# A change to a kernel

A Trainium2 kernel in raw Bass. Each change is traced through the code before it is run; then its result is given, and at the end why.

## The inputs

From the reference program:

~~~python
kernel_name = 'mk_conv_preact_d2_conv_nchw256_r2_e0f8a0'
~~~

The reference program's inputs, by name, type and shape:

~~~text
x: float32 [4, 128, 32, 32]
L0_conv_w_off: float32 [27, 128, 3, 3]
L0_conv_b_off: float32 [27]
L0_conv_weight: float32 [128, 128, 3, 3]
L0_conv_bias: float32 [128]
L0_conv_gamma: float32 [128]
L0_conv_beta: float32 [128]
L1_conv_w1: float32 [128, 128, 3, 3]
L1_conv_gamma1: float32 [128]
L1_conv_beta1: float32 [128]
L1_conv_w2: float32 [128, 128, 3, 3]
L1_conv_gamma2: float32 [128]
L1_conv_beta2: float32 [128]
~~~

## The kernel

This version passes the check below. Parts that the changes do not touch are left out, as marked.

~~~python
from contextlib import ExitStack
import concourse.bass as bass
from concourse import mybir
F32 = mybir.dt.float32
F32R = mybir.dt.float32r
I32 = mybir.dt.int32
ALU = mybir.AluOpType
ACT = mybir.ActivationFunctionType
AX = mybir.AxisListType
B, C, H, W = 4, 128, 32, 32
P = 128
K = 3
TAPS = K * K
HW = H * W
OFFC = 3 * TAPS
GRP = 32
EPS = 1e-5
BIG = 512
FOLDS = 4
REACH = 2
WR, WC = 6, 19
KW = WR * WC
HALF = W // 2
COL0 = (0, W - WC)
PAIRS = (H + K - 1) // 2
CH = (PAIRS + 1) // 2
CHUNKS = B * CH
HAT = TAPS * (WR + WC)
HATS = 4
PATCHES = 4
STACK = 3 * GRP
VSLOTS = 18
WROWS = 8
WGRPS = H // WROWS
SPECULATED = 3
RING = 2
ROWS = H + 2
PW = W + 2
TR = P // W
NT = HW // P
TILES = B * NT
def build(nc, x, w_off, b_off, wd, bias, gamma, beta, w1, g1, be1, w2, g2, be2, out):
# ... lines 43 to 45 left out
    xt = nc.dram_tensor("xt", ((B * (H + K) + K) * W, 2 * P), F32).ap()
    xt_rows = xt.rearrange("(r w) c -> r w c", w=W)
    with ExitStack() as ctx:
        def sb(name, shape, dt=F32, of=None):
            return (of or ctx).enter_context(nc.sbuf_tensor(name, shape, dt))
        def sem(name):
            return ctx.enter_context(nc.semaphore(name))
# ... lines 53 to 70 left out
        zpad = sb("zpad", [K * W, 2 * P])
        ident = sb("ident", [P, P])
        g32 = sb("g32", [P, P])
        g16 = sb("g16", [P, P])
        ones = sb("ones", [P, P])
# ... lines 76 to 121 left out
        PS = ctx.enter_context(nc.psum_tensor("PS", [P, 2 * B, BIG], F32))
        OFF_PS = [PS[0:STACK, 4 + m, :] for m in range(4)]
        OM_PS = [PS[:, 4 + m, 0:4 * STACK].rearrange("p (j y c) -> p j y c", j=4, y=K) for m in range(4)]
        T_PS = [PS[:, 2 * m:2 * m + 2, :].rearrange("p a (k c) -> p (a k) c", c=P) for m in range(2)]
        S_PAIR = [PS[0:KW, u, :].rearrange("p (t n) -> p t n", n=P // 2) for u in range(2)]
        S_LAST = PS[0:KW, 2, 0:P]
        WD_PS = [PS[:, m, 0:K * P] for m in (6, 2, 3)]
        V_PS = [PS[:, 3 + 2 * u:5 + 2 * u, 0:2 * TAPS * HALF] for u in range(2)]
        O_PS = PS[:, 7, 0:WROWS * W]
        Q_PS = PS[:, 2, P:P + K * P]
        FZ_PS = [PS[:, m, 0:P] for m in range(2)]
        FO_PS = [PS[:, 2 + m, 0:P] for m in range(2)]
# ... lines 134 to 139 left out
        gn_in, gn_mean, gn_dev, gn_msq, gn_var, gn_std, gn_ok = (
            sem(n) for n in ("gn_in", "gn_mean", "gn_dev", "gn_msq", "gn_var", "gn_std", "gn_ok"))
# ... lines 142 to 166 left out
        POOL_CHUNKS = 3
        ACT_STORES = (4, 6)
        v_bias, v_gamma, v_beta, v_g1, v_be1, v_g2, v_be2 = (vec[:, i:i + 1] for i in range(7))
        def order(n, b):
            return {GN0: min(b, 2), GN8: 3 + 2 * b, GN1: 4 + 2 * b, BN1: 3 + 2 * B, BN2: 4 + 2 * B}[n]
        IN_LOOP = [(n, b) for b in range(B - 1) for n in (GN8, GN1) if (n, b) != (GN1, B - 2)]
        def images(n, b):
            return slice(b, B if n == GN0 and b == 2 else b + 1)
        def group_sums(n, b):
            at = images(n, b)
            if n == GN0:
                return PS[:, 7, at], PS[:, 7, B + at.start:B + at.stop]
            bank, col = (2, P) if (n, b) in IN_LOOP else (7, 0)
            col += 4 * (2 * b + (n == GN1))
            return PS[:, bank, col:col + 1], PS[:, bank, col + 2:col + 3]
        def scale_of(n, b):
            return nsm[:, n, 8, b:b + 1]
        def shift_of(n, b):
            return nsm[:, n, 9, b:b + 1]
        def inner(img, b):
            r = b % RING * ROWS + 1
            return img[:, r:r + H, 1:1 + W]
        def plain(b):
            return xb[:, b, :]
        def chunk(m, n):
            return m[:, n // 2, (n % 2) * BIG:(n % 2 + 1) * BIG]
        def ychunk(n):
            return plain(n // 2)[:, (n % 2) * BIG:(n % 2 + 1) * BIG]
        def chunk_rows(img, n):
            r = n // 2 % RING * ROWS + 1 + (n % 2) * (H // 2)
            return img[:, r:r + H // 2, 1:1 + W]
        def square(a):
            return a.rearrange("p (h w) -> p h w", w=W)
        def pixels(b):
            r = (K + b * (H + K)) * W
            return xt[r:r + HW, :].rearrange("(k p) c -> p k c", p=P)
        def pairs(n):
            return 1 if n % CH == CH - 1 else 2
        def pair_no(n, u):
            return n // CH * PAIRS + 2 * (n % CH) + u
        def pairs_through(n):
            return pair_no(n, pairs(n) - 1) + 1
        def patches_through(n):
            return sum(16 * 2 * pairs(m) for m in range(n % PATCHES, n + 1, PATCHES))
        def taps_at(n, u):
            s = 4 * (n % CH) + 2 * u
            return (K, TAPS) if s == 0 else (0, 2 * K) if s == H else (0, TAPS)
        def by_pair(m, n):
            return m[:, n % 2, :].rearrange("k (u t p) -> k u t p", u=2, t=TAPS)
        def first_taps(n):
            return min(TAPS - 1, taps_at(n, pairs(n) - 1)[1])
        def om_at(n, ch):
            at = (n % CH) * GRP + ch + 2 * K
            m = omr[:, n // CH, :, :, :].rearrange("p y j c -> p (y j c)")[:, at:at + K * (CH * GRP - K)]
            return m.rearrange("p (y c) -> p y c", y=K)[:, :, 0:K]
        def hat_rows(n):
            return hat[:, n % HATS, 0:TAPS * WR]
        def hat_cols(n):
            return hat[:, n % HATS, TAPS * WR:HAT]
# ... lines 226 to 240 left out
        TAP_ORDER = [[K + 1] + [k for k in range(TAPS) if k != K + 1], [k for k in range(TAPS) if k != K + 1] + [K + 1]]
        def tap_rows(h, k):
            return (1 if (h, k // K) == (0, 0) else 0), H // 2 - (1 if (h, k // K) == (1, K - 1) else 0)
        def tap_out(m, h, k):
            r0, r1 = tap_rows(h, k)
            return square(m)[:, r0:r1, :]
        def tap_in(img, b, h, k):
            r0, r1 = tap_rows(h, k)
            r = b % RING * ROWS + h * (H // 2) + k // K
            return img[:, r + r0:r + r1, k % K:k % K + W]
        PIECES = ((8, 7), (6, 5, 4), (3, 2), (1, 0))
        def piece_at(n, place):
            m = 2 * n + place - 5
            b, r = m // (2 * CH), m % (2 * CH)
            return (b, r // 4, r % 4) if 0 <= b < B and r < 4 * WGRPS else None
        def ends_in(n):
            p = piece_at(n, 0)
            return p[0:2] if p and p[2] == len(PIECES) - 1 else None
        PIECES_SPECULATED = sum(piece_at(n, place) is not None for n in range(SPECULATED) for place in range(2))
        assert PIECES_SPECULATED == 1
        TERN = SPECULATED
        TURNS = [TERN + m for m in (11, 12, 13, 14, 15, 20)]
        woff_sum = PS[:, 0, 0:TAPS * OFFC].rearrange("p (y x o) -> p x y o", y=K, x=K)
        def woff_part(lo):
            return woffT[:, lo, :, :].rearrange("p x (y g) -> p x y g", y=K)[:, :, :, 0:OFFC]
        block = ctx.enter_context(nc.Block())
        @block.sync
        def _(sp):
            for h in range(2):
                sp.dma_start(chunk(xs, h), chunk(x_v, h)).then_inc(x_half[h], 16)
            for b in range(1, B):
                sp.dma_start(xs[:, b, :], x_v[:, b, :]).then_inc(x_in[b], 16)
            sp.dma_start(wraw[0][:, :], w1.rearrange(flat)).then_inc(w1_in, 16)
            sp.dma_start(wraw[1][:, :], w2.rearrange(flat)).then_inc(w2_in, 16)
            for i, v in enumerate((bias, gamma, beta, g1, be1, g2, be2)):
                sp.dma_start(vec[:, i:i + 1], v.rearrange("(c a) -> c a", a=1)).then_inc(vec_in, 16)
            sp.wait_ge(pads, 11)
            for b in range(B + 1):
                r = b * (H + K) * W
                sp.dma_start(xt[r:r + K * W, :], zpad[:, :]).then_inc(zpad_out, 16)
            def store_pixels(b):
                sp.wait_ge(xtlo_ok, b + 1)
                sp.dma_start(pixels(b), xtt[:, b % 2, :, :, :].rearrange("p k a c -> p k (a c)").bitcast(F32)).then_inc(xt_out[b], 16)
            def replicate(b):
                sp.wait_ge(mask_ok, b + 1)
                for ky in range(1, K):
                    for src, dst, j in ((0, ky * GRP, 0), (P - ky * GRP, 0, 1)):
                        n = P - ky * GRP if j == 0 else ky * GRP
                        sp.dma_start(omr[dst:dst + n, b, K - 1 - ky, j:j + H // 4, :],
                                     omr[src:src + n, b, K - 1, 0:H // 4, :]).then_inc(rep_in[b], 16)
            def fetch_patches(n):
                b = n // CH
                if n % CH == 0:
                    sp.wait_ge(xt_out[b], 16)
                if n >= PATCHES:
                    sp.wait_ge(v_mm, pairs_through(n - PATCHES))
                    sp.wait_ge(patch_in[n % PATCHES], patches_through(n - PATCHES))
                for m in range(2 * pairs(n)):
                    r, c = b * (H + K) + 4 * (n % CH) + 2 * (m // 2), COL0[m % 2]
                    sp.dma_start(patch[:, n % PATCHES, m, :, :].rearrange("p a c -> p (a c)").bitcast(F32),
                                 xt_rows[r:r + WR, c:c + WC, :]).then_inc(patch_in[n % PATCHES], 16)
            store_pixels(0)
            replicate(0)
            sp.wait_ge(zpad_out, 16 * (B + 1))
            store_pixels(1)
            fetch_patches(0)
            fetch_patches(1)
            store_pixels(2)
            replicate(1)
            fetch_patches(2)
            store_pixels(3)
            fetch_patches(3)
            for n in range(PATCHES, CHUNKS):
                fetch_patches(n)
                if n - PATCHES in (0, 1):
                    replicate(2 + n - PATCHES)
            for n in range(CHUNKS - PATCHES, CHUNKS):
                sp.wait_ge(patch_in[n % PATCHES], patches_through(n))
            for n in range(2 * B):
                if n not in ACT_STORES:
                    sp.wait_ge(out_ok[n], 1)
                    sp.dma_start(chunk(out_v, n), ychunk(n)).then_inc(out_done, 16)
            sp.wait_ge(out_done, 16 * 2 * B)
        @block.gpsimd
        def _(pool):
            g = nc.gpsimd
            g.memset(ident[:, :], 1.0).then_inc(gps, 1)
            g.memset(g32[:, :], 0.25).then_inc(gps, 1)
            g.memset(g16[:, :], 0.125).then_inc(gps, 1)
            g.iota(ci[:, 0:1], [[0, 1]], base=0, channel_multiplier=1).then_inc(tabs, 1)
            g.iota(coli[:, :], [[-1, K], [1, WC]], base=1, channel_multiplier=0).then_inc(tabs, 1)
            g.iota(rowi[:, :], [[1, WR]], base=-2, channel_multiplier=0).then_inc(tabs, 1)
            pool.wait_ge(gps, 3)
            g.affine_select(out=ident[:, :], in_=ident[:, :], compare_op=ALU.is_equal, fill=0.0, base=0,
                            pattern=[[-1, P]], channel_multiplier=1).then_inc(consts, 1)
            for m, n in ((g32, 4), (g16, 8)):
                v = m[:, :].rearrange("p (g n) -> p g n", n=n)
                g.affine_select(out=v, in_=v, compare_op=ALU.is_ge, fill=0.0, base=0,
                                pattern=[[-n, P // n], [0, n]], channel_multiplier=1).then_inc(gps, 1)
            pool.wait_ge(gps, 5)
            for m, n in ((g32, 4), (g16, 8)):
                v = m[:, :].rearrange("p (g n) -> p g n", n=n)
                g.affine_select(out=v, in_=v, compare_op=ALU.is_ge, fill=0.0, base=n - 1,
                                pattern=[[n, P // n], [0, n]], channel_multiplier=-1).then_inc(consts, 1)
            for img in (xhi, xlo):
                m = img[:, :, :].bitcast(F32)
                by_image = m.rearrange("p (b r) w -> p b r w", b=RING)
                for border in (by_image[:, :, 0, :], by_image[:, :, ROWS - 1, :], by_image[:, :, 1:ROWS - 1, 0:PW:PW - 1]):
                    g.memset(border, 0.0).then_inc(pads, 1)
            for border in (omr[:, :, :, 0:CH:CH - 1, :].rearrange("p b y j c -> p (b y) j c"), omc[:, :, 0:W],
                           omc[:, :, (H + 1) * W:ROWS * W], omr[:, :, K - 1, 1:CH - 1, OFFC:GRP], zpad[:, :]):
                g.memset(border, 0.0).then_inc(pads, 1)
            g.memset(ones[:, :], 1.0).then_inc(consts, 1)
            g.iota(bxi[:, :], [[0, K], [1, K]], base=-1, channel_multiplier=0).then_inc(consts, 1)
            g.iota(colw[:, :], [[1, W]], base=0, channel_multiplier=0).then_inc(consts, 1)
            g.iota(byi[:, :], [[TR, NT], [1, K], [0, K], [1, TR]], base=-1, channel_multiplier=0).then_inc(consts, 1)
            def fold_weights(i, level):
                n = C * TAPS >> level + 1
                if level == 0:
                    pool.wait_ge((w1_in, w2_in)[i], 16)
                else:
                    pool.wait_ge(tern_fold, FOLDS * i + level)
                src = fold[i] if level else wraw[i]
                g.tensor_tensor(fold[i][:, 0:n], src[:, 0:n], src[:, n:2 * n], ALU.add).then_inc(tern_fold, 1)
            def low_parts(b):
                pool.wait_ge(xn_ok, 1) if b == 0 else pool.wait_ge(xn_late, b - 1)
                pool.wait_ge(xhi_ok, b + 1)
                g.tensor_tensor(inner(xlo, b), square(plain(b)), inner(xhi, b), ALU.subtract).then_inc(xlo_pool, 1)
            low_parts(0)
            low_parts(2)
            def distances(n):
                if n == 0:
                    pool.wait_ge(tab_ok, 2)
                if n % CH == 0:
                    pool.wait_ge(rep_in[n // CH], 64)
                if n >= HATS:
                    pool.wait_ge(vt_ok, n - HATS + 1)
                g.tensor_tensor(hat_rows(n).rearrange("p (y x r) -> p y x r", y=K, x=K),
                                om_at(n, 0).unsqueeze(3).to_broadcast([P, K, K, WR]),
                                rtab[:, :].unsqueeze(1).unsqueeze(1).to_broadcast([P, K, K, WR]), ALU.subtract).then_inc(hat_d, 1)
                g.tensor_tensor(hat_cols(n).rearrange("p (y x j) -> p y x j", y=K, x=K),
                                om_at(n, TAPS).unsqueeze(3).to_broadcast([P, K, K, WC]),
                                ctab[:, :, :].unsqueeze(1).to_broadcast([P, K, K, WC]), ALU.subtract).then_inc(hat_d, 1)
            def outer(n):
                pool.wait_ge(hat_d, 2 * n + 2)
                pool.wait_ge(hat_ok, n + 1)
                if n >= 2:
                    pool.wait_ge(vt_ok, n - 1)
                g.tensor_tensor(rowm[:, n % 2, :, :].rearrange("p (y x) r -> p y x r", y=K),
                                hat_rows(n).rearrange("p (y x r) -> p y x r", y=K, x=K),
                                om_at(n, 2 * TAPS).unsqueeze(3).to_broadcast([P, K, K, WR]), ALU.mult).then_inc(rowm_ok, 1)
                pool.wait_ge(rowm_ok, n + 1)
                if n >= 2:
                    pool.wait_ge(s_mm, 3 * (n - 1))
                g.tensor_tensor(vt[:, n % 2, :, :].rearrange("p t (r j) -> p t r j", r=WR),
                                rowm[:, n % 2, :, :].unsqueeze(3).to_broadcast([P, TAPS, WR, WC]),
                                hat_cols(n).rearrange("p (t j) -> p t j", t=TAPS).unsqueeze(2)
                                .to_broadcast([P, TAPS, WR, WC]), ALU.mult).then_inc(vt_ok, 1)
            def add_y(b, h):
                pool.wait_ge(y_norm, b + 1)
                g.tensor_tensor(chunk(xs, 2 * b + h), chunk(xs, 2 * b + h), ychunk(2 * b + h), ALU.add).then_inc(x1_ok, 1)
            for n in range(-5, CHUNKS):
                if 0 <= n + 3 < CHUNKS:
                    outer(n + 3)
                if n + 5 < CHUNKS:
                    distances(n + 5)
                if n == -4:
                    for level in range(FOLDS):
                        fold_weights(0, level)
                if 0 <= n < FOLDS:
                    fold_weights(1, n)
                if n >= CH and n % CH in (7, 8):
                    add_y(n // CH - 1, n % CH - 7)
            for n in range(POOL_CHUNKS):
                pool.wait_ge(f_relu, n + 1)
                g.tensor_tensor(ychunk(n), ychunk(n), chunk(xs, n), ALU.add).then_inc(out_ok[n], 1)
        @block.tensor
        def _(pe):
            t = nc.tensor
            pe.wait_ge(consts, 3)
            pe.wait_ge(woff_in, 16)
            v = woff_raw[:, :].rearrange("o (c k) -> o k c", k=TAPS)
            for k in range(TAPS):
                last = t.transpose(PS[:, 0, k * OFFC:(k + 1) * OFFC], v[:, k, :], ident[0:OFFC, 0:OFFC])
            last.then_inc(woff_t, 1)
            def turn_deformable(m):
                if m == 0:
                    pe.wait_ge(wd_in, 16)
                v = wd_raw[:, :].rearrange("o (c k) -> o k c", k=TAPS)
                for k in range(K * m, K * m + K):
                    last = t.transpose(WD_PS[m][:, (k % K) * P:(k % K + 1) * P], v[:, k, :], ident[:, :])
                last.then_inc(wd_t, 1)
            def group_mean(n, b):
                pe.wait_ge(gn_in, order(n, b) + 1)
                t.matmul(group_sums(n, b)[0], (g16 if n == GN8 else g32)[:, :], mv[:, n, images(n, b), 0],
                         start=True, stop=True).then_inc(gn_mean, 1)
            def group_square(n, b):
                pe.wait_ge(gn_dev, order(n, b) + 1)
                t.matmul(group_sums(n, b)[1], (g16 if n == GN8 else g32)[:, :], nsm[:, n, 1, images(n, b)],
                         start=True, stop=True).then_inc(gn_msq, 1)
            group_mean(GN0, 0)
            group_square(GN0, 0)
            for m in range(K):
                turn_deformable(m)
            def turn_image(b):
                if b < 2:
                    pe.wait_ge(xn_ok, b + 1)
                else:
                    pe.wait_ge(xn_late, b - 1)
                    pe.wait_ge(xtlo_ok, b - 1)
                if b == 1:
                    pe.wait_ge(wd_ok, K)
                for k in range(NT):
                    last = t.transpose(T_PS[b % 2][:, k, :], plain(b)[:, k * P:(k + 1) * P], ident[:, :])
                last.then_inc(xt_mm, 1)
            def offset_part(b, h, part):
                if (b, h, part) == (0, 0, 0):
                    pe.wait_ge(xhi_top, 1)
                elif not part:
                    pe.wait_ge(xhi_ok, b + 1)
                elif b in (0, 2):
                    pe.wait_ge(xlo_pool, b // 2 + 1)
                else:
                    pe.wait_ge(xlo_ok, b // 2 + 1)
                if (b, h) == (1, 0):
                    pe.wait_ge(wd_ok, 1)
                if (b, h) == (1, 1):
                    pe.wait_ge(gn_var, order(GN0, 2) + 1)
                if b >= 2:
                    pe.wait_ge(off_sum, 2 * b + h - 3)
                r = b % RING * ROWS + 1 + h * (H // 2)
                for kx, lo in PASSES[part]:
                    last = t.matmul(OFF_PS[(2 * b + h) % 4], woffT[:, lo, kx, :], (xhi, xlo)[part][:, r:r + H // 2, kx:kx + W],
                                    start=(part, lo, kx) == (0, 0, 0), stop=(part, kx) == (1, K - 1))
                    for sums, n, at in SUMS.get((b, h, part), ()):
                        if (kx, lo) == at:
                            sums(GN0, n)
                if part:
                    last.then_inc(off_mm, 1)
            PASSES = [[(kx, lo) for lo in range(2) for kx in range(K)], [(kx, 0) for kx in range(K)]]
            def turn_offsets(b):
                if b == 0:
                    pe.wait_ge(pads, 11)
                pe.wait_ge(off_tail, 2 * b + 2)
                for step in range(K):
                    if step:
                        pe.wait_ge(off_t, 2 * (K * b + step))
                    for j in range(4):
                        for half in range(2):
                            ky = (step + half) % K
                            at = slice(ky * GRP, ky * GRP + GRP)
                            r = 4 * (4 * half + j) + ky
                            ins = t.transpose(OM_PS[(2 * b + half) % 4][:, j, ky, :], omc[at, b % 2, r * W:r * W + P], ident[at, at])
                            if j == 3:
                                ins.then_inc(off_t, 1)
            SUMS = {(0, 0, 0): ((group_mean, 1, (2, 0)), (group_square, 1, (1, 1))),
                    (1, 0, 0): ((group_mean, 2, (0, 0)), (group_square, 2, (2, 1)))}
            def offset_conv(b, h):
                for part in range(2):
                    offset_part(b, h, part)
            pe.wait_ge(woff_ok, 1)
            pe.wait_ge(pads, 6)
            for part in range(2):
                for h in range(2):
                    offset_part(0, h, part)
            turn_image(0)
            offset_part(1, 0, 0)
            turn_offsets(0)
            offset_part(1, 0, 1)
            turn_image(1)
            offset_conv(1, 1)
            turn_image(2)
            offset_conv(2, 0)
            turn_offsets(1)
            turn_image(3)
            offset_conv(2, 1)
            offset_conv(3, 0)
            def turn_pairs_out(n):
                pe.wait_ge(vt_ok, n + 1)
                if n:
                    pe.wait_ge(slo_ok, 3 * n - 1)
                else:
                    pe.wait_ge(xtlo_ok, B)
                for tap in range(first_taps(n)):
                    for u in range(pairs(n)):
                        at = slice(u * P // 2, (u + 1) * P // 2)
                        ins = t.transpose(S_PAIR[u][:, tap, :], vt[at, n % 2, tap, :], ident[at, at])
                        if tap == first_taps(n) - 1:
                            ins.then_inc(s_mm, 1 if pairs(n) == 2 else 3)
            def turn_last_out(n):
                if pairs(n) == 2:
                    if n:
                        pe.wait_ge(slo_ok, 3 * n)
                    t.transpose(S_LAST, vt[:, n % 2, TAPS - 1, :], ident[:, :]).then_inc(s_mm, 1)
            def sample(n, u):
                if u >= pairs(n):
                    return
                pe.wait_ge(slo_ok, 3 * n + 3)
                pe.wait_ge(patch_in[n % PATCHES], patches_through(n))
                before = [p for p in range(n) if pairs(p) > u]
                if before:
                    pe.wait_ge(vlo_ok, pair_no(before[-1], u) + 1)
                elif n == 0:
                    pe.wait_ge(off_sum, 2 * B - 2 + 2 * u)
                hi, lo = (by_pair(m, n)[:, u, :, :].rearrange("k t (q w) -> k q t w", q=2) for m in (shi, slo))
                t0, t1 = taps_at(n, u)
                for e in range(2):
                    m = 2 * u + e
                    at = (slice(None), slice(None), slice(t0, t1), slice(e * HALF, (e + 1) * HALF))
                    v = V_PS[u][:, e, :].rearrange("c (q t w) -> c q t w", q=2, t=TAPS)[:, :, t0:t1, :]
                    t.matmul(v, patch[:, n % PATCHES, m, 0, :], hi[at], start=True, stop=False)
                    t.matmul(v, patch[:, n % PATCHES, m, 0, :], lo[at], start=False, stop=False)
                    last = t.matmul(v, patch[:, n % PATCHES, m, 1, :], hi[at], start=False, stop=True)
                last.then_inc(v_mm, 1)
            def combine(b, k, piece):
                if piece == 0:
                    pe.wait_ge(vlo_ok, pair_no(CH * b + 2 * k + 1, 1) + 1)
                    if (b, k) != (0, 0):
                        pe.wait_ge(y_ok, WGRPS * b + k)
                if piece == 1:
                    pe.wait_ge(vlo_ok, pair_no(CH * b + 2 * k + 2, 0) + 1)
                for tap in PIECES[piece]:
                    ky, kx = K - 1 - tap // K, tap % K
                    s = (WROWS * k + ky) % 16
                    hi, lo = (m[:, s:s + WROWS, tap, :] for m in (vhi, vlo))
                    w = K * ky + kx
                    t.matmul(O_PS, wdhi[:, w, :], hi, start=(tap == TAPS - 1), stop=False)
                    t.matmul(O_PS, wdhi[:, w, :], lo, start=False, stop=False)
                    last = t.matmul(O_PS, wdlo[:, w, :], hi, start=False, stop=(tap == 0))
                last.then_inc(o_mm, 1)
            def far_turn():
                pe.wait_ge(far_in, 1)
                t.transpose(PS[0:1, 2, P:2 * P], far[:, B:B + 1], ident[:, :]).then_inc(far_t, 1)
            def tern_sums(step):
                if step == 0:
                    pe.wait_ge(tern_in, 1)
                    t.transpose(Q_PS[0:6, 0:P], tw[:, 0:6], ident[:, :]).then_inc(tern_tr, 1)
                else:
                    pe.wait_ge(tern_rd, 1)
                    t.matmul(Q_PS[:, P:P + 12], ones[0:6, :], tw[0:6, 8:20], start=True, stop=True).then_inc(tern_bc, 1)
            def turn_ternary(i):
                pe.wait_ge(tern_ok, i // K + 1)
                if i:
                    pe.wait_ge(q_ok, i)
                v = wraw[i // K][:, :].rearrange("o (c k) -> o k c", k=TAPS)
                for k in range(K):
                    last = t.transpose(Q_PS[:, k * P:(k + 1) * P], v[:, i % K * K + k, :], ident[:, :])
                last.then_inc(q_t, 1)
            def beside(n):
                if n == 1:
                    far_turn()
                    return far_ok, 1
                if n == TERN + 5:
                    tern_sums(0)
                    return tern_rd, 1
                if n == TERN + 6:
                    tern_sums(1)
                    return tern_th, 1
                if n in TURNS:
                    turn_ternary(TURNS.index(n))
                    return q_ok, TURNS.index(n) + 1
                for b in range(B - 1):
                    for m, first in ((GN8, CH * (b + 1) + 3), (GN1, CH * (b + 2) + 1)):
                        if (m, b) in IN_LOOP and n == first:
                            group_mean(m, b)
                            return gn_dev, order(m, b) + 1
                        if (m, b) in IN_LOOP and n == first + 1:
                            group_square(m, b)
                            return gn_var, order(m, b) + 1
                return None
            def slot(n):
                if n >= 0:
                    sample(n, 0)
                if n == 0:
                    turn_offsets(B - 1)
                    turn_pairs_out(n + 2)
                    turn_last_out(n + 2)
                if piece_at(n, 0):
                    combine(*piece_at(n, 0))
                if n >= 0:
                    sample(n, 1)
                used = None
                if n > 0 and n + 1 < CHUNKS:
                    pe.wait_ge(slo_ok, 3 * n + 6)
                    used = beside(n)
                if n and n + 2 < CHUNKS:
                    turn_pairs_out(n + 2)
                if piece_at(n, 1):
                    combine(*piece_at(n, 1))
                if n and n + 2 < CHUNKS:
                    if used:
                        pe.wait_ge(*used)
                    turn_last_out(n + 2)
            def conv_part(q, b, h, part, done):
                src, ready = ((xhi, xhi_ok), (xlo, xlo_ok))[part] if done is c1_mm else ((xhi, r1hi_ok), (xlo, r1lo_ok))[part]
                pe.wait_ge(ready, (B, 2)[part] + b + 1 if done is c1_mm else 2 * b + h + 1 + (h == 0))
                for i, k in enumerate(TAP_ORDER[part]):
                    last = t.matmul(tap_out(PS[:, 2 * b + h, :], h, k), q[:, k, :], tap_in(src, b, h, k),
                                    start=(i == 0 and part == 0), stop=(i == TAPS - 1 and part == 1))
                if part:
                    last.then_inc(done, 1)
            def convolutions():
                between = {(0, 0): [(group_mean, GN1, B - 2)],
# ... lines 644 to 674 left out
            with pe.Else():
                t.matmul(O_PS, wdhi[:, 0, :], vhi[:, 0:WROWS, TAPS - 1, :], start=False, stop=True).then_inc(o_mm, 1)
                pe.wait_ge(shi_ok, 3 * (SPECULATED + 2))
                pe.wait_ge(vt_ok, SPECULATED + 4)
# ... lines 679 to 682 left out
                for b in range(B):
                    with pe.Fori(0, TAPS) as k:
                        it = b * TAPS + k
                        for j in range(NT):
# ... lines 687 to 689 left out
                            win = [xwin[:, part, j % 2, :, :].rearrange("p r w -> p (r w)") for part in range(2)]
                            t.matmul(FZ_PS[j % 2], win[0], n(wdhi), start=True, stop=False)
                            t.matmul(FZ_PS[j % 2], win[1], n(wdhi), start=False, stop=False)
                            t.matmul(FZ_PS[j % 2], win[0], n(wdlo), start=False, stop=True).then_inc(f_zmm, 1)
                        for pt in range(NT):
                            pe.wait_ge(f_z, (it + 1) * NT + 2)
# ... lines 696 to 715 left out
        def _(act):
# ... lines 717 to 725 left out
            def root(n, b):
                if n in (GN8, GN1):
                    act.wait_ge(gn_var, order(n, b) + 1)
                    a.activation(nsm[:, n, 3, images(n, b)], nsm[:, n, 2, images(n, b)], ACT.Sqrt).then_inc(gn_std, 1)
                    return
                if n in (BN1, BN2):
                    act.wait_ge(gn_in, order(n, b) + 1)
                    var = mv[:, n, 0:1, 1]
                else:
                    act.wait_ge(gn_msq, order(n, b) + 1)
                    var = group_sums(n, b)[1]
                a.activation(nsm[:, n, 3, images(n, b)], var, ACT.Sqrt, bias=eps[:, 0:1]).then_inc(gn_std, 1)
            def heads(n, b):
                act.wait_ge(gn_ok, order(n, b) + 1)
                if b >= RING:
                    act.wait_ge(off_mm if n == GN0 else c1_mm, 2 * (b - RING) + 2)
                parts = ((0, H // 2 + 1, xhi_top), (H // 2 + 1, H, xhi_ok)) if (n, b) == (GN0, 0) else ((0, H, xhi_ok),)
                for r0, r1, done in parts:
                    a.activation(inner(xhi, b)[:, r0:r1, :], square(xs[:, b, :])[:, r0:r1, :], ACT.Identity,
                                 bias=shift_of(n, b), scale=scale_of(n, b)).then_inc(done, 1)
            def whole(n, b):
                a.activation(plain(b), xs[:, b, :], ACT.Identity, bias=shift_of(n, b),
                             scale=scale_of(n, b)).then_inc(xn_ok, 1)
            def normalise_y(b):
                act.wait_ge(gn_ok, order(GN8, b) + 1)
                a.activation(plain(b), plain(b), ACT.Identity, bias=shift_of(GN8, b),
                             scale=scale_of(GN8, b)).then_inc(y_norm, 1)
            def tail(n):
                act.wait_ge(off_mm, n + 1)
                b, h = n // 2, n % 2
                if n == 0:
                    act.wait_ge(boff_in, 16)
                if b >= 2 and h == 0:
                    act.wait_ge(off_t, 2 * K * (b - 1))
                a.activation(omc[:, b % 2, (1 + h * (H // 2)) * W:(1 + (h + 1) * (H // 2)) * W], OFF_PS[n % 4],
                             ACT.Identity, bias=boffc[:, 0:1]).then_inc(off_tail, 1)
            def pixels_hi(b):
                act.wait_ge(xt_mm, b + 1)
                if b >= 2:
                    act.wait_ge(xt_out[b - 2], 16)
                a.activation(xtt[:, b % 2, :, 0, :], T_PS[b % 2], ACT.Copy).then_inc(xthi_ok, 1)
            def masks(b):
                act.wait_ge(off_sum, 2 * b + 2)
                v = omr[:, b, K - 1, 0:H // 4, 2 * TAPS:OFFC]
                a.activation(v, v, ACT.Sigmoid).then_inc(mask_ok, 1)
            def hats(n):
                v = hat[:, n % HATS, :]
                act.wait_ge(hat_d, 2 * n + 2)
                a.activation(v, v, ACT.Abs).then_inc(hat_a, 1)
                act.wait_ge(hat_a, n + 1)
                a.activation(v, v, ACT.Relu, scale=-1.0, bias=1.0).then_inc(hat_ok, 1)
            def weights_hi(n):
                act.wait_ge(s_mm, 3 * n + pairs(n) + (pairs(n) == 1) * 2)
                if n >= 2:
                    act.wait_ge(v_mm, pairs_through(n - 2))
                for u in range(pairs(n)):
                    a.activation(by_pair(shi, n)[:, u, 0:first_taps(n), :], S_PAIR[u][:, 0:first_taps(n), :],
                                 ACT.Copy).then_inc(shi_ok, 1 if pairs(n) == 2 else 3)
                if pairs(n) == 2:
                    act.wait_ge(s_mm, 3 * n + 3)
                    a.activation(by_pair(shi, n)[:, :, TAPS - 1, :], S_LAST.rearrange("k (u p) -> k u p", u=2),
                                 ACT.Copy).then_inc(shi_ok, 1)
            def sampled_hi(n, u):
                if u >= pairs(n):
                    return
                act.wait_ge(v_mm, pair_no(n, u) + 1)
                for src, places in v_parts(n, u):
                    last = a.activation(places(vhi), src, ACT.Copy)
                last.then_inc(vhi_ok, 1)
            def output(b, k):
                if k == 0:
                    act.wait_ge(xt_mm, b + 1)
                act.wait_ge(o_mm, len(PIECES) * (WGRPS * b + k + 1))
                a.activation(plain(b)[:, k * WROWS * W:(k + 1) * WROWS * W], O_PS, ACT.Identity, bias=v_bias).then_inc(y_ok, 1)
            def centre_weights(i):
                act.wait_ge(tern_th, 1)
                a.activation(wraw[i][:, :], wraw[i][:, :], ACT.Identity, bias=tw[:, 36 + i:37 + i]).then_inc(tern_c, 1)
            def copy_weights(i):
                act.wait_ge(q_t, i + 1)
                a.activation((q1, q2)[i // K][:, i % K * K:i % K * K + K, :],
                             Q_PS.rearrange("p (k o) -> p k o", k=K), ACT.Copy).then_inc(q_ok, 1)
# ... lines 807 to 836 left out
            def finish():
# ... lines 838 to 847 left out
                for n, hi in [(1, 1), (0, 1), (1, 0)] + [(n, hi) for n in range(2, 2 * B) for hi in (1, 0)]:
                    if (n, hi) == (0, 1):
                        act.wait_ge(r1_first, 1)
                    if hi and n // 2 >= RING:
                        act.wait_ge(c2_mm, 2 * (n // 2 - RING) + 2)
                    dst, src, done = ((chunk(r1, n), PS[:, n, :], r1_ok), (chunk_rows(xhi, n), square(PS[:, n, :]), r1hi_ok))[hi]
                    a.activation(dst, src, ACT.Relu, bias=shift_of(BN1, 0), scale=scale_of(BN1, 0)).then_inc(done, 1)
                root(BN2, 0)
# ... lines 856 to 862 left out
            def deformable_hi(m):
                act.wait_ge(wd_t, m + 1)
                a.activation(wdhi[:, K * m:K * m + K, :], WD_PS[m].rearrange("p (k o) -> p k o", k=K),
                             ACT.Copy).then_inc(wd_hi, 1)
# ... lines 867 to 953 left out
        def _(dve):
            d = nc.vector
            steps = [0]
            def link(ins):
                steps[0] += 1
                ins.then_inc(dch, 1)
                dve.wait_ge(dch, steps[0])
# ... lines 961 to 964 left out
            def small(n, b):
                return [nsm[:, n, i, images(n, b)] for i in range(10)]
            def square_plus(out, a_, c_, scratch):
                if a_.shape[-1] == 1:
                    return d.scalar_tensor_tensor(out=out, in0=a_, scalar=a_, in1=c_, op0=ALU.mult, op1=ALU.add)
                link(d.tensor_tensor(scratch, a_, a_, ALU.mult))
                return d.tensor_tensor(out, scratch, c_, ALU.add)
            def deviation(n, b):
                s = small(n, b)
                dve.wait_ge(gn_mean, order(n, b) + 1)
                d.tensor_scalar(s[4], group_sums(n, b)[0], -1.0, None, ALU.mult)
                link(d.tensor_tensor(s[0], mv[:, n, images(n, b), 0], group_sums(n, b)[0], ALU.subtract))
                square_plus(s[1], s[0], mv[:, n, images(n, b), 1], s[3]).then_inc(gn_dev, 1)
            def variance(n, b):
                s = small(n, b)
                if n in (BN1, BN2):
                    dve.wait_ge(gn_in, order(n, b) + 1)
                    d.tensor_scalar(s[4], mv[:, n, 0:1, 0], -1.0, None, ALU.mult)
                    d.tensor_scalar(s[7], mv[:, n, 0:1, 1], EPS, -0.5, ALU.add, ALU.mult).then_inc(gn_var, 1)
                elif n != GN0:
                    dve.wait_ge(gn_msq, order(n, b) + 1)
                    d.tensor_scalar(s[2], group_sums(n, b)[1], EPS, None, ALU.add)
                    d.tensor_scalar(s[7], group_sums(n, b)[1], EPS, -0.5, ALU.add, ALU.mult).then_inc(gn_var, 1)
# ... lines 988 to 1009 left out
            def half_stats(n, b, h):
                src = xs[:, b, :] if n != GN8 else plain(b)
                return d.bn_stats(st[:, n, 2 * b + h, :], src[:, h * BIG:(h + 1) * BIG])
            def image_stats(n, b, last=True, halves=(0, 1)):
                for h in halves:
                    if (n, b) == (GN0, 0):
                        dve.wait_ge(x_half[h], 16)
                    ins = half_stats(n, b, h)
                link(ins)
                ins = d.bn_aggr(mv[:, n, b, :], st[:, n, 2 * b:2 * b + 2, :])
                if last:
                    ins.then_inc(gn_in, 1)
            def stats_x1(b):
                dve.wait_ge(x1_ok, 2 * b + 2)
                image_stats(GN1, b)
            def tails(n, b):
                dve.wait_ge(xhi_ok, (B if n == GN1 else 0) + b + 1)
                dve.wait_ge(xn_late, b - 1) if (n, b) == (GN0, B - 1) else dve.wait_ge(xn_ok, (2 if n == GN1 else 0) + b + 1)
                d.tensor_tensor(inner(xlo, b), square(plain(b)), inner(xhi, b), ALU.subtract).then_inc(xlo_ok, 1)
            def weights_extreme(m):
                i = m // 2
                if m % 2 == 0:
                    dve.wait_ge((w1_in, w2_in)[i], 16)
                d.tensor_reduce(tw[:, 3 * i + 1 + m % 2:3 * i + 2 + m % 2], wraw[i][:, :], AX.X,
                                (ALU.max, ALU.min)[m % 2]).then_inc(tern_ex, 1)
            def weights_sums():
                dve.wait_ge(tern_fold, 2 * FOLDS)
                for i in range(2):
                    d.tensor_reduce(tw[:, 3 * i:3 * i + 1], fold[i][:, 0:C * TAPS >> FOLDS], AX.X, ALU.add)
                dve.wait_ge(tern_ex, 4)
                v = tw[:, 0:6].rearrange("p (i c) -> p i c", c=3)[:, :, 2]
                d.tensor_scalar(v, v, -1.0, None, ALU.mult).then_inc(tern_in, 1)
            def weights_reduce():
                dve.wait_ge(tern_tr, 1)
                d.tensor_reduce(tw[0:6, 6:7], Q_PS[0:6, 0:P], AX.X, ALU.add)
                link(d.tensor_reduce(tw[0:6, 7:8], Q_PS[0:6, 0:P], AX.X, ALU.max))
                d.tensor_scalar(tw[0:6, 8:14], ident[0:6, 0:6], tw[0:6, 6:7], None, ALU.mult)
                d.tensor_scalar(tw[0:6, 14:20], ident[0:6, 0:6], tw[0:6, 7:8], None, ALU.mult).then_inc(tern_rd, 1)
            def weights_thresholds():
                mean, top, low, third, upper, lower, neg = (tw[:, 24 + 2 * m:26 + 2 * m] for m in range(7))
# ... lines 1050 to 1060 left out
            def below(i):
                dve.wait_ge(tern_c, i + 1)
                dve.wait_ge(tern_th, 1)
                if i:
                    dve.wait_ge(tern_ok, i)
                d.tensor_scalar(wscr[:, :], wraw[i][:, :], tw[:, 34 + i:35 + i], None, ALU.is_lt).then_inc(tern_b, 1)
            def ternary(i):
                dve.wait_ge(tern_b, i + 1)
                d.scalar_tensor_tensor(out=wraw[i][:, :], in0=wraw[i][:, :], scalar=tw[:, 32 + i:33 + i], in1=wscr[:, :],
                                       op0=ALU.is_gt, op1=ALU.subtract).then_inc(tern_ok, 1)
            def tern_step(step):
                if step < 4:
                    weights_extreme(step)
                elif step == 4:
                    weights_sums()
                elif step == 5:
                    weights_reduce()
                elif step == 6:
                    weights_thresholds()
                elif step < 11:
                    (below, ternary)[(step - 7) % 2]((step - 7) // 2)
            def largest(b):
                dve.wait_ge(off_sum, 2 * b + 2)
                ins = d.tensor_reduce(far[:, b:b + 1], omr[:, b, K - 1, 0:H // 4, 0:2 * TAPS], AX.XY, ALU.max,
                                      apply_absolute_value=True)
                if b == B - 1:
                    link(ins)
                    d.tensor_reduce(far[:, B:B + 1], far[:, 0:B], AX.X, ALU.max).then_inc(far_in, 1)
            def reach():
                dve.wait_ge(far_t, 1)
                link(d.tensor_reduce(far[0:1, B + 1:B + 2], PS[0:1, 2, P:2 * P], AX.X, ALU.max))
                d.tensor_scalar(fari[0:1, 0:1], far[0:1, B + 1:B + 2], float(REACH), None, ALU.is_le).then_inc(far_ok, 1)
            def weights_lo(n):
                for u in range(pairs(n)):
                    dve.wait_ge(shi_ok, 3 * n + (u + 1 if pairs(n) == 2 else 3))
                    src, hi, lo = (m[:, 0:first_taps(n), :] for m in (S_PAIR[u], by_pair(shi, n)[:, u, :, :], by_pair(slo, n)[:, u, :, :]))
                    d.tensor_tensor(lo, src, hi, ALU.subtract).then_inc(slo_ok, 1 if pairs(n) == 2 else 3)
                if pairs(n) == 2:
                    dve.wait_ge(shi_ok, 3 * n + 3)
                    d.tensor_tensor(by_pair(slo, n)[:, :, TAPS - 1, :], S_LAST.rearrange("k (u p) -> k u p", u=2),
                                    by_pair(shi, n)[:, :, TAPS - 1, :], ALU.subtract).then_inc(slo_ok, 1)
            def sampled_lo(n, u):
                if u >= pairs(n):
                    return
                dve.wait_ge(vhi_ok, pair_no(n, u) + 1)
                for src, places in v_parts(n, u):
                    last = d.tensor_tensor(places(vlo), src, places(vhi), ALU.subtract)
                last.then_inc(vlo_ok, 1)
# ... lines 1109 to 1128 left out
            def sums_read(n):
                if n == 1:
                    reach()
                if n in (TERN + 5, TERN + 6):
                    tern_step(n - TERN)
                for b in range(B - 1):
                    for m, first in ((GN8, CH * (b + 1) + 3), (GN1, CH * (b + 2) + 1)):
                        if (m, b) in IN_LOOP and n == first:
                            deviation(m, b)
                        if (m, b) in IN_LOOP and n == first + 1:
                            variance(m, b)
            def slot(n):
                if n >= 0:
                    sampled_lo(n, 0)
                    sums_read(n)
                    sampled_lo(n, 1)
                if n + 2 < CHUNKS:
                    weights_lo(n + 2)
                beside(n)
            def finish():
# ... lines 1149 to 1165 left out
                def conv_stats(n, done):
                    for m in range(2 * B):
                        dve.wait_ge(done, m + 1)
                        ins = d.bn_stats(st[:, n, m, :], PS[:, m, :])
                    link(ins)
                    d.bn_aggr(mv[:, n, 0, :], st[:, n, :, :]).then_inc(gn_in, 1)
# ... lines 1172 to 1174 left out
                dve.wait_ge(gn_ok, order(BN1, 0) + 1)
                d.tensor_scalar(chunk(r1, 0), PS[:, 0, :], scale_of(BN1, 0), shift_of(BN1, 0), ALU.mult, ALU.add).then_inc(r1_first, 1)
                dve.wait_ge(r1_first, 1)
                d.tensor_scalar(chunk(r1, 0), chunk(r1, 0), 0.0, None, ALU.max).then_inc(r1_first, 1)
# ... lines 1179 to 1186 left out
                for n in range(2 * B):
                    d.scalar_tensor_tensor(out=ychunk(n), in0=PS[:, n, :], scalar=scale_of(BN2, 0), in1=chunk(r1, n),
                                           op0=ALU.mult, op1=ALU.add).then_inc(f_scaled, 1)
                for n in range(POOL_CHUNKS, 2 * B):
# ... lines 1191 to 1208 left out
            def deformable_lo(m):
                dve.wait_ge(wd_hi, m + 1)
                d.tensor_tensor(wdlo[:, K * m:K * m + K, :], WD_PS[m].rearrange("p (k o) -> p k o", k=K),
                                wdhi[:, K * m:K * m + K, :], ALU.subtract).then_inc(wd_ok, 1)
            def whole_late(b):
                dve.wait_ge(gn_ok, order(GN0, b) + 1)
                d.tensor_scalar(plain(b), xs[:, b, :], scale_of(GN0, b), shift_of(GN0, b), ALU.mult, ALU.add).then_inc(xn_late, 1)
# ... lines 1216 to 1227 left out
            def pixels_lo(b):
                dve.wait_ge(xthi_ok, b + 1)
                d.tensor_tensor(xtt[:, b % 2, :, 1, :], T_PS[b % 2], xtt[:, b % 2, :, 0, :], ALU.subtract).then_inc(xtlo_ok, 1)
            def offsets(n):
                dve.wait_ge(off_t, 2 * K * (n // 2 + 1))
                d.tensor_reduce(omr[:, n // 2, K - 1, 4 * (n % 2):4 * (n % 2) + 4, 0:OFFC],
                                OM_PS[n % 4][:, :, :, 0:OFFC].rearrange("p j y c -> p j c y"), AX.X, ALU.add).then_inc(off_sum, 1)
# ... lines 1235 to 1308 left out
                        def step(ins):
                            done[0] += 1
                            ins.then_inc(f_any, 1)
                            dve.wait_ge(f_any, it * 7 + 1 + done[0])
# ... lines 1313 to 1363 left out
_INS = ["x", "L0_conv_w_off", "L0_conv_b_off", "L0_conv_weight", "L0_conv_bias", "L0_conv_gamma", "L0_conv_beta",
        "L1_conv_w1", "L1_conv_gamma1", "L1_conv_beta1", "L1_conv_w2", "L1_conv_gamma2", "L1_conv_beta2"]
def kernel(**inputs):
# ... lines 1367 to 1371 left out
    for name in _INS:
        arrays[f"in_{name}"] = a = np.ascontiguousarray(inputs[name])
        args.append(nc.dram_tensor(f"in_{name}", a.shape, mybir.dt.from_np(a.dtype), kind="ExternalInput").ap())
    out = nc.dram_tensor("out", (B, C, H, W), F32, kind="ExternalOutput").ap()
# ... lines 1376 to 1379 left out
~~~

## The check

Each version is built for the chip and then run in the instruction-level simulator with its race detector on. The run must end, and the outputs must be finite and agree with the reference within bounds. A version can fail by a data race, a semaphore race, a deadlock, NaN or inf, wrong values, a read of memory that it has not written, or a refusal by the build. The simulator fills memory that was never written with NaN and refuses most reads of bytes that still belong to an earlier tile.

## Change 1, to the kernel above

~~~diff
--- before.py
+++ after.py
@@ -438,8 +438,14 @@
                 pe.wait_ge(gn_dev, order(n, b) + 1)
                 t.matmul(group_sums(n, b)[1], (g16 if n == GN8 else g32)[:, :], nsm[:, n, 1, images(n, b)],
                          start=True, stop=True).then_inc(gn_msq, 1)
+            def idle_products(n):
+                for _ in range(n):
+                    t.matmul(PS[:, 7, P:2 * P], g32[:, :], ident[:, :], start=True, stop=True)
+            idle_products(3)
             group_mean(GN0, 0)
+            idle_products(1)
             group_square(GN0, 0)
+            idle_products(6)
             for m in range(K):
                 turn_deformable(m)
             def turn_image(b):
~~~

### Trace

1. The diff has one hunk, in the PE program before `turn_deformable`.
   - It adds `idle_products(n)`: n matmuls with output `PS[:, 7, P:2 * P]`, stationary `g32`, moving `ident`, `start=True, stop=True`, and no semaphore increment or wait.
   - It adds `idle_products(3)` before `group_mean(GN0, 0)`.
   - It adds `idle_products(1)` between `group_mean(GN0, 0)` and `group_square(GN0, 0)`.
   - It adds `idle_products(6)` after `group_square(GN0, 0)`.
   - It touches PSUM bank 7, columns 128 to 255, on all four quadrants. No semaphore count changes.

2. Operands. Both inputs are fp32 [128,128]; the output is 128 fp32 columns, 512 bytes, inside one 2 KiB bank. It is a legal matmul target. Are `g32` and `ident` finished by then? PE opens with `pe.wait_ge(consts, 3)`. The first three `consts` increments come from the final `affine_select` on `ident` and those on `g32` and `g16`; the increment for `ones` comes later. All values are written and finite, so this closes.

3. First call, three products. Does anything else use bank 7 yet? The earlier PE work is `PS[:, 0, k * OFFC:...]`, bank 0. The printed reader of bank 7 here is DVE's `deviation(GN0, 0)`, which waits on `dve.wait_ge(gn_mean, order(n, b) + 1)`. With `order(GN0, 0) = 0`, that is gn_mean >= 1. The only increment so far would come from `group_mean(GN0, 0)`, issued after the three products. The Trainium skill's page on TensorE says matmuls start and complete in program order, so the three have finished when gn_mean reaches 1. This call is clean.

4. Values and written bits. `group_sums(GN0, 0)` has `at = slice(0, 1)`, so the mean lies at `PS[:, 7, 0:1]` and the square at `PS[:, 7, 4:5]`. The idle output starts at column 128, so no bytes overlap. Does `start=True` destroy the sums? It clears the written bits of the bank and not its data, and both group sums are single matmuls with start and stop, with no accumulation open. By bytes alone the numbers stay right.

5. Second call, one product. PE order is now:
   - `group_mean(GN0, 0)` writes `PS[:, 7, 0:1]` and raises gn_mean to 1;
   - the idle matmul writes `PS[:, 7, 128:256]`, with no wait;
   - `pe.wait_ge(gn_dev, 1)`, then `group_square`.

   DVE, once gn_mean >= 1, runs `d.tensor_scalar(s[4], group_sums(n, b)[0], ...)` and then the subtract with `group_sums(n, b)[0]`. Both read bank 7 on all 128 partitions. Is the idle write ordered before these reads? It follows the increment, so gn_mean = 1 does not cover it. Is it ordered after them? The only wait on DVE is gn_dev, and it sits behind the idle matmul, inside `group_square`. Neither direction holds. PE write and DVE read share a bank and every quadrant.

6. Does it matter that the columns are disjoint? The Trainium skill's page on PSUM says a TensorE write and a VectorE read of one bank and quadrant collide even at disjoint columns, and that the guard must be by bank. Before the change, nothing from PE stood between `group_mean` and the gn_dev wait, so the reads had bank 7 to themselves. The printed code elsewhere keeps the same rule: `offset_part(1, 1, ...)`, which writes `OFF_PS[3]` in bank 7, first waits `gn_var` at `order(GN0, 2) + 1`.

7. Third call, six products. `group_square` raises gn_msq to 1. ACT's `root(GN0, 0)` waits `gn_msq` at 1 and reads `var = group_sums(n, b)[1]`, `PS[:, 7, 4:5]`. PE issues six more writes to bank 7 immediately, with no wait on gn_std or gn_var. This is the same conflict with ScalarE as reader, over a longer span. The code that raises `gn_var` for GN0 is left out and is not needed for this.

8. Later places. `turn_deformable` writes banks 6, 2 and 3, away from bank 7. The next bank 7 use, `group_mean(GN0, 1)`, is on PE after the idle products. Semaphore totals are unchanged, so no wait can starve and no deadlock arises.

9. Weighing. Operands, initialisation, counts and values hold. The idle product after `group_mean` and the six after `group_square` write bank 7 while DVE and ACT may read it, with nothing ordering them. The earliest is the single product against `deviation(GN0, 0)`. The next is the six products against `root(GN0, 0)`. The forecast is a PSUM bank conflict reported by the race detector. The remaining doubt is whether the detector counts disjoint columns of one bank.

Verdict before the run: it fails with a data race (chance of passing: 12 in 100).

### Result

The version failed with a data race.

~~~text
PsumBankConflict: PSUM bank conflict (core 0): DVE READ(PS) and the earlier PE WRITE(PS) both use PSUM bank 7, partitions 0-31, and nothing orders them: the earlier instruction is PE instruction #14 and engine DVE is only synchronized with PE instructions through #13.
Prior Instruction I-767 :  PE Matmult out=[dt.float32@PS_set+3712:[[4096, 128], [1, 128]]] in=[dt.float32@ident_set:[[128, 128], [1, 128]], dt.float32@g32_set:[[128, 128], [1, 128]]] start_tensor_calc=True stop_tensor_calc=True tile_size=(128, 128) tile_position=(0, 0) 
Current Instruction I-5654 : DVE TensorScalarPtr wait:S[gn_mean]>=1 out=[dt.float32@nsm_set+16:[[200, 128], [1, 1]]] in=[dt.float32@PS_set+3584:[[4096, 128], [1, 1]], -1] op0=AluOpType.mult reverse0=False op1=AluOpType.bypass reverse1=False apply_transpose=False is_tensor_scalar_addr=False is_scalar_tensor_tensor=False is_tensor_tensor_scan=False negate_second_output=False 
~~~

## Trying a fix

Step 5 found it. PE #14, I-767, is the idle product after `group_mean(GN0, 0)`, offset 3712 = 7 * 512 + 128. I-5654 is the `tensor_scalar` in `deviation(GN0, 0)`, reading 3584, column 0 of bank 7, ordered only through #13. Step 7's six products need the same cure.

~~~diff
--- before.py
+++ after.py
@@ -441,5 +441,5 @@
             def idle_products(n):
                 for _ in range(n):
-                    t.matmul(PS[:, 7, P:2 * P], g32[:, :], ident[:, :], start=True, stop=True)
+                    t.matmul(PS[:, 5, P:2 * P], g32[:, :], ident[:, :], start=True, stop=True)
             idle_products(3)
             group_mean(GN0, 0)
~~~

All ten products stay in place and leave bank 7 to the sums. In the printed code bank 5 is first used by `OFF_PS[1]`: PE writes it later with `start=True`, and `tail(1)` reads it after `off_mm` reaches 2, which also covers the products. Counts, values and PSUM size stay the same. The remaining risk is a left-out early access to bank 5, which looks unlikely. Chance of passing: 93 in 100.

The patched version passed the check.

The pass confirms that moving the products off bank 7 removes the reported conflict; the patched version was not run on a chip. The patch cures the fault, keeps all ten products in their places and adds no wait, so no overlap is given up. No run tested the three calls apart, so the six products' conflict with ACT is not proven. That no left-out line uses bank 5 early was a guess.

## Why change 1 failed

The deciding rule, given by the message and by the Trainium skill's PSUM page, is that order is needed per bank and quadrant, not per address. In the kernel before the change, the `gn_dev` wait directly followed `group_mean`, so PE left bank 7 alone during the reads.

A chip would be exposed too: when the accesses overlap, the page reports a collision error, with wrong data for most colliding reads.

The trace in hindsight. The forecast before the first run was right. Step 5 decided it, naming the exact pair, and step 6 supplied the bank rule. The result settles the closing doubt: the detector does count disjoint columns of one bank. Step 7's second conflict, the six products against `root(GN0, 0)` on ACT, is not named by the message and remains likely. The patched version does not have it, since all ten idle products moved to bank 5. Step 7 set aside the left-out code that raises `gn_var` for GN0 without resting on it.

To carry over. When an unsynchronised TensorE instruction is inserted after a matmul whose semaphore releases a PSUM reader, check whether it writes the reader's bank and quadrants before the next wait that covers that read, even at other columns.
